# A change to a kernel

A Trainium2 kernel in raw Bass. Each change is traced through the code before it is run; then its result is given, and at the end why.

## The inputs

From the reference program:

~~~python
kernel_name = 'mk_decoder_postln_d1_seqx_r4_7a6b06'
~~~

The reference program's inputs, by name, type and shape:

~~~text
x: float32 [16, 256, 512]
ctx_2048: float32 [16, 256, 512]
L0_attn_Wq: float32 [512, 512]
L0_attn_Wk: float32 [512, 512]
L0_attn_Wv: float32 [512, 512]
L0_attn_Wo: float32 [512, 512]
L0_attn_lambda_q1: float32 [16]
L0_attn_lambda_k1: float32 [16]
L0_attn_lambda_q2: float32 [16]
L0_attn_lambda_k2: float32 [16]
L0_attn_subln_weight: float32 [32]
L0_xattn_Wq: float32 [256, 256]
L0_xattn_bq: float32 [256]
L0_xattn_Wk: float32 [256, 256]
L0_xattn_bk: float32 [256]
L0_xattn_Wv: float32 [256, 256]
L0_xattn_bv: float32 [256]
L0_xattn_Wo: float32 [256, 256]
L0_xattn_bo: float32 [256]
L0_ffn_W_up: float32 [2048, 512]
L0_ffn_W_gate: float32 [2048, 512]
L0_ffn_W_down: float32 [512, 2048]
~~~

## The kernel

This version passes the check below. Parts that the changes do not touch are left out, as marked.

~~~python
from contextlib import ExitStack
import concourse.bass as bass
from concourse import mybir
f32, f16, f8 = mybir.dt.float32, mybir.dt.float16, mybir.dt.float8e4
ALU, ACT, AX = mybir.AluOpType, mybir.ActivationFunctionType, mybir.AxisListType
P = 128
NB, T, D = 16, 256, 512
TB, KB = T // P, D // P
HEADS = 16
HD = D // HEADS // 2
NM = 2 * HEADS
CH = T
HC = CH // HEADS
E = 2048
EB = E // P
# ... lines 16 to 19 left out
W_UP = 256.0
P_SHIFT = 32.0
ROWS_A = 96
ROWS_B = 98
GROUPS = 8
GCOLS = 1024
CHUNK = 1024
# ... lines 27 to 71 stand in the diff
        for c in range(n + AV_LAG + 2):
            g = c // per + LOOK[st]
            if c < n:
                o.append(("S", st, c))
            o.extend(late.pop(c, []))
            if c < n and g < GROUPS:
                at = g * A_ITEMS[st] + (c % per) * share
                o.extend(("A", st, at + i) for i in range(share))
                if c % per == per - 1:
                    o.append(("TM", st, g))
                    late.setdefault(c + 1, []).append(("T", st, g))
# ... lines 83 to 90 stand in the diff
                if st == 1:
                    o.append(("AVE", 1, done))
                    if done % 4 == 3:
                        late.setdefault(c + 1, []).append(("R1", done // 4))
                        late.setdefault(c + 2, []).append(("R1N", done // 4))
                elif done % 4 == 3:
# ... lines 97 to 128 stand in the diff
assert len(B_ITEMS) % 2 == 0 and len(A_RING) % 2 == 0 and len(SUMS) % 2 == 0
LAST_IN_SLOT = {n: [s for s in B_ITEMS[n::2] if s[0] != "GAP"][-1] for n in range(2)}
# ... lines 131 to 139 stand in the diff
class Signal:
    def __init__(self, sem, keys, step=1, base=0):
        self.sem, self.step, self.keys, self.base = sem, step, list(keys), base
        self.place = {k: n + 1 for n, k in enumerate(self.keys)}
        assert len(self.place) == len(self.keys)
    def at(self, batch, key):
        return batch * (len(self.keys) * self.step) + (self.place[key] * self.step + self.base)
def decoder_kernel(nc, xT, x, ctx_in, wa, wx, w_ffn, sub_w, lam_in, b_qk, b_v, b_o, out):
    ctx = ExitStack()
    with ctx:
        def sb(name, shape, dt):
            return ctx.enter_context(nc.sbuf_tensor(name, shape, dt))
        def sem(name):
            return ctx.enter_context(nc.semaphore(name))
# ... lines 154 to 164 left out
        xr = area_act[:, 4096:5120].rearrange("p (b n) -> p b n", b=TB)
        x2 = area_act[:, 5120:6144].rearrange("p (b n) -> p b n", b=TB)
        attn = area_act[:, 6144:7168]
        work = area_act[:, 7168:8192]
# ... lines 169 to 175 left out
        act_h = sb("act_h", [P, 1024], f16)
        act_l = sb("act_l", [P, 1024], f16)
        ctx_h = sb("ctx_h", [P, 1024], f16)
        ctx_l = sb("ctx_l", [P, 1024], f16)
        qk_h = sb("qk_h", [P, 2048], f16)
        qk_l = sb("qk_l", [P, 2048], f16)
        sums = sb("sums", [P, 2, 1056], f32)
        v1 = sb("v1", [P, TB * HEADS, 65], f16)
        v2 = sb("v2", [P, KB * HEADS, 33], f16)
        fx_h = sb("fx_h", [P, 1024], f16)
        fx_l = sb("fx_l", [P, 1024], f16)
# ... lines 187 to 225 left out
        def bank_b(s):
            return ps_b[:, slot_b[s], :]
# ... lines 228 to 248 left out
        b_full = Signal(sem("b_full"), [s for s in B_ITEMS if s[0] not in FFN_KINDS and s[0] != "GAP"])
# ... lines 250 to 253 left out
        hi_done = Signal(sem("hi_done"), keys("XS", "CS", "QK", "VV", "V2", "K2", "AT", "X1", "Q2", "OT"))
        lo_done = Signal(sem("lo_done"), keys("XS", "CS", "QK", "VV", "V2", "K2", "AT", "X1", "Q2", "OT"))
        full_done = Signal(sem("full_done"), keys("V2", "K2", "Q2"))
        y_done = Signal(sem("y_done"), [("LN1",), ("LN2",)])
# ... lines 258 to 260 left out
        sub_dve = Signal(sem("sub_dve"), [s for s in keys("SUB") if not sub_on_pool(*s[1:])])
        max_split = Signal(sem("max_split"), keys("TM"))
        ms_done = Signal(sem("ms_done"), keys("R1"))
        rms_done = Signal(sem("rms_done"), keys("R1"))
        attn_done = Signal(sem("attn_done"), keys("R1N", "R2"))
        var_done = Signal(sem("var_done"), [("LN1",), ("LN2",)])
# ... lines 267 to 273 stand in the diff
        tanh_done = Signal(sem("tanh_done"), range(EB // 2))
        hid_done = Signal(sem("hid_done"), range(EB // 2))
        hid_hi = Signal(sem("hid_hi"), range(EB // 2))
        hid_lo = Signal(sem("hid_lo"), range(EB // 2))
        fy_done = Signal(sem("fy_done"), range(TB))
# ... lines 279 to 281 left out
        flink = Signal(sem("flink"), [(s, k) for s in FFN for k in range(LINKS.get(s[0], 0))])
        def cast_of(st, c):
            return (cast_act if cast_on_act(st, c) else cast_dve), ("CAST", st, c)
        def sub_of(st, c):
            return (sub_pool if sub_on_pool(st, c) else sub_dve), ("SUB", st, c)
# ... lines 287 to 301 stand in the diff
        def chunk_index(st, c):
            return c if st == 1 else CHUNKS[1] + c
        def chunk_before(st, c, n):
            i = chunk_index(st, c) - n
            if i < 0:
                i += len(chunks)
# ... lines 308 to 316 stand in the diff
                if s[0] not in FFN_KINDS:
                    attention(0, s)
            with eng.Fori(1, NB) as b:
                for s in ORDER:
                    if s[0] in FFN_KINDS:
                        feed_forward(b - 1, s)
                    else:
                        attention(b, s)
            for s in FFN:
                feed_forward(NB - 1, s)
        @block.sync
        def _(sp):
            sp.dma_start(raw[0], wa).then_inc(s_w[0], 16)
            sp.dma_start(raw[1][:, 0:2048], wx).then_inc(s_w[0], 16)
            sp.dma_start(sub_sb, sub_w).then_inc(s_const, 16)
            sp.dma_start(b_qk_sb, b_qk).then_inc(s_const, 16)
            sp.dma_start(b_o_sb, b_o).then_inc(s_const, 16)
            sp.dma_start(bv_row[:, :], b_v.partition_broadcast(P)).then_inc(s_const, 16)
            sp.dma_start(lam_sb[:, :], lam_in.partition_broadcast(P)).then_inc(s_const, 16)
            sp.dma_start(raw[2], w_ffn[2]).then_inc(s_w[3], 16)
            sp.wait_ge(s_set, 1)
            sp.dma_start(raw[0], w_ffn[0]).then_inc(s_w[1], 16)
            sp.wait_ge(s_set, 2)
            sp.dma_start(raw[1], w_ffn[1]).then_inc(s_w[2], 16)
# ... lines 341 to 347 stand in the diff
                elif s[0] == "LOADX":
                    wait_last(sp, norm_done, b, ("LN2",))
                    sp.dma_start(xr, x[b, :, :].rearrange("(k p) t -> p k t", p=P)).then_inc(x_in.sem, 16)
                elif s[0] == "QK":
                    i = s[1]
                    if i == 0:
                        wait_last(sp, b_full, b, ("S", 2, CHUNKS[2] - 1))
                        if isinstance(b, int):
                            sp.wait_ge(s_set_pool, 7)
                    sp.wait_ge(hi_done.sem, hi_done.at(b, s))
                    sp.wait_ge(lo_done.sem, lo_done.at(b, s))
                    for which, op in ((0, q_op), (1, k_op)):
                        for r, half in enumerate((qk_h, qk_l, qk_h, qk_l) if which == 0 else (qk_h, qk_l, qk_l, qk_h)):
                            src = half[:, i * 1024:(i + 1) * 1024].rearrange("p (c w t) -> p c w t", c=2, w=2)
                            sp.dma_start(op[16 * r:16 * r + 16, i * 4096:(i + 1) * 4096], src[:, :, which, :])\
                                .then_inc(ops1_in[i].sem, 16)
                elif s[0] == "Q2":
                    sp.wait_ge(hi_done.sem, hi_done.at(b, s))
                    sp.wait_ge(lo_done.sem, lo_done.at(b, s))
                    for r, half in enumerate((qk_h, qk_l, qk_h, qk_l)):
                        sp.dma_start(q_op[16 * r:16 * r + 16, :], half[:, 0:1024].rearrange("p (c t) -> p c t", c=2))\
                            .then_inc(ops2_in.sem, 16)
                elif s[0] == "AT":
                    sp.wait_ge(b_full.sem, b_full.at(b, ("S", 1, CHUNKS[1] - 1)))
                    for r, half in enumerate((ctx_h, ctx_l, ctx_l, ctx_h)):
                        sp.dma_start(k_op[16 * r:16 * r + 16, :], half[:, :].rearrange("p (c t) -> p c t", c=2))\
                            .then_inc(ops2_in.sem, 16)
                elif s[0] == "T":
                    st, g = s[1], s[2]
                    sp.wait_ge(a_free.sem, a_free.at(b, s))
                    sp.dma_start(q_op[96:98, g * GCOLS:(g + 1) * GCOLS], mrow[:, g % NG, :])\
                        .then_inc(max_in[g % NG].sem, 16)
            def feed_forward(b, s):
                if s[0] == "FN":
                    tb = s[1]
                    sp.wait_ge(f_out.sem, f_out.at(b, tb))
                    sp.dma_start(out[b, tb * P:(tb + 1) * P, :], x2[:, tb, :]).then_inc(stored.sem, 16)
            run(sp, attention, feed_forward)
            sp.wait_ge(stored.sem, stored.at(NB - 1, 1))
        @block.tensor
        def _(pe):
# ... lines 389 to 399 left out
            def b_slot(b, s):
                n, peeled, own = B_ITEMS.index(s), isinstance(b, int), s[0] in FFN_KINDS
                before = [t for t in B_ITEMS[n % 2:n:2] if t[0] != "GAP"]
                if peeled:
                    before = [t for t in before if (t[0] in FFN_KINDS) == own]
                if before:
                    signal, key = b_release(before[-1])
                    shift = (before[-1][0] not in FFN_KINDS) - (not own)
                    pe.wait_ge(signal.sem, signal.at(b + shift, key))
                elif own:
                    signal, key = b_release(LAST_IN_SLOT[n % 2])
                    pe.wait_ge(signal.sem, signal.at(b, key))
                else:
                    signal, key = b_release(LAST_IN_SLOT[n % 2])
                    wait_last(pe, signal, b, key)
            def a_slot(b, s):
                n = A_RING.index(s)
                if n >= 2:
                    pe.wait_ge(a_free.sem, a_free.at(b, A_RING[n - 2]))
                else:
# ... lines 420 to 429 stand in the diff
                        cb = 2 * s[1] + c
                        for w in range(2):
                            last = product(dst[:, c * 512 + w * 256:c * 512 + w * 256 + 256],
# ... lines 433 to 445 stand in the diff
                        last = product(dst[:, tb * 256:(tb + 1) * 256],
# ... lines 447 to 456 stand in the diff
                        last = product(dst[:, ob * 512:(ob + 1) * 512],
                                       lambda k: (wx_h[:, w, k, ob * P:(ob + 1) * P], wx_l[:, w, k, ob * P:(ob + 1) * P]),
                                       lambda k: (hi[:, k * D:(k + 1) * D], lo[:, k * D:(k + 1) * D]), TB)
                    last.then_inc(b_full.sem, 1)
                elif kind == "A":
# ... lines 462 to 478 left out
                elif kind == "T":
                    st, g = s[1], s[2]
                    a_slot(b, s)
                    pe.wait_ge(max_split.sem, max_split.at(b, ("TM", st, g)))
                    pe.transpose(bank_a(s).bitcast(f16)[0:16, 0:P], mhl[:, g % NG, :], ident16[:, :])\
                        .then_inc(a_full.sem, 1)
                elif kind == "S":
# ... lines 486 to 501 left out
                    last.then_inc(b_full.sem, 1)
                elif kind == "AV":
# ... lines 504 to 511 left out
                    if c == 0:
                        need = ("VV",) if st == 1 else ("V2",)
                        pe.wait_ge(hi_done.sem, hi_done.at(b, need))
                        pe.wait_ge(lo_done.sem, lo_done.at(b, need))
                    signal, key = cast_of(st, c)
                    pe.wait_ge(signal.sem, signal.at(b, key))
                    signal, key = sub_of(st, c)
                    pe.wait_ge(signal.sem, signal.at(b, key))
                    buf = chunk_index(st, c) % NPH
                    start = first
                    for j in range(2):
                        for tb in range(TB if st == 1 else KB):
                            for kb in range(TB if st == 1 else 1):
                                for part in (prob_hi, prob_lo):
                                    if st == 1:
                                        col, r = j * 512 + kb * T + tb * P, j * TB + tb
                                        rhs, width = v1[:, kb * HEADS + c, :], 65
                                    else:
                                        col, r = j * 512 + tb * P, ((c // 2) % 2) * KB + tb
                                        rhs, width = v2[:, (2 * (c % 2) + j) * HEADS + c // 2, :], 33
                                    last = pe.matmul(ps_v[:, r * width:(r + 1) * width], part[buf][:, col:col + P],
# ... lines 533 to 546 stand in the diff
                        last = product(dst[:, tb * 512:(tb + 1) * 512],
# ... lines 548 to 554 stand in the diff
                            last = pe.transpose(dst[:, cb * D + tb * P:cb * D + tb * P + P],
                                                attn[:, tb * CH + cb * P:tb * CH + cb * P + P], ident[:, :])
                    last.then_inc(b_full.sem, 1)
            def take_wait(dst):
# ... lines 559 to 565 stand in the diff
                    for k in range(KB):
                        for tb in range(TB):
# ... lines 568 to 574 stand in the diff
                        pe.wait_ge(fx_hi.sem, fx_hi.at(b, ("FT",)))
                    dst = bank_b(s)
                    take_wait(dst[:, 0:1])
                    for j in range(2):
                        e = 2 * s[1] + j
                        for w in range(2):
                            for k in range(KB):
                                for half in (fx_h, fx_l):
                                    last = pe.matmul(dst[:, (2 * j + w) * T:(2 * j + w + 1) * T],
                                                     w8[:, w, k * E + e * P:k * E + e * P + P],
                                                     half[:, k * T:(k + 1) * T],
                                                     start=k == 0 and half is fx_h, stop=k == KB - 1 and half is fx_l)
                    last.then_inc(f_full.sem, 1)
                elif kind == "DN":
                    tb, p = s[1], s[2]
                    n = EB // D_PARTS
                    if p == 0:
                        if tb == 1:
                            pe.wait_ge(fy_done.sem, fy_done.at(b, 0))
                        else:
                            pe.wait_ge(hid_hi.sem, hid_hi.at(b, EB // 2 - 1))
                            pe.wait_ge(hid_lo.sem, hid_lo.at(b, EB // 2 - 1))
# ... lines 597 to 606 left out
        def _(act):
            act.wait_ge(s_w[0], 32)
            act.wait_ge(s_const, 80)
            for w in range(4):
                src = raw[0][:, w * 2048:(w + 1) * 2048]
                dst = wa_h[:, w, :, :].rearrange("p k n -> p (k n)")
                if w == 3:
                    act.wait_ge(s_set_pool, 4)
                act.activation(dst, src, ACT.Copy, scale=sub_s if w == 3 else W_UP)
            act.activation(wx_h[:, :, :, :].rearrange("p w k n -> p (w k n)"), raw[1][:, 0:2048], ACT.Copy, scale=W_UP)\
                .then_inc(s_set_act, 1)
            act.wait_ge(s_set, 3)
            act.activation(lam2, lam2, ACT.Exp).then_inc(s_set_act, 1)
            def attention(b, s):
# ... lines 621 to 627 stand in the diff
                        wait_last(act, ops2_in, b, "x")
                        act.wait_ge(ctx_loaded.sem, ctx_loaded.at(b, "x"))
# ... lines 630 to 641 stand in the diff
                    act.activation(v2[:, :, 16:32], work.rearrange("p (h e) -> p h e", e=16), ACT.Copy)\
                        .then_inc(hi_done.sem, 1)
                elif kind in ("K2", "Q2"):
                    act.wait_ge(full_done.sem, full_done.at(b, s))
# ... lines 646 to 653 stand in the diff
                elif kind == "S":
                    st, c = s[1], s[2]
                    act.wait_ge(b_full.sem, b_full.at(b, s))
                    before, same = chunk_before(st, c, N32)
                    signal, key = sub_of(*before)
                    if same:
                        act.wait_ge(signal.sem, signal.at(b, key))
                    else:
                        wait_last(act, signal, b, key)
                    act.activation(prob32[chunk_index(st, c) % N32], bank_b(s), ACT.Exp, scale=SCALE)\
# ... lines 664 to 667 left out
                elif kind == "AVE":
# ... lines 669 to 677 left out
                    act.activation(sums[:, n % 2, (i % 4) * width:(i % 4 + 1) * width], ps_v[:, 0:width],
                                   ACT.Copy).then_inc(av_free.sem, 1)
            def cast_chunk(eng, b, st, c):
                eng.wait_ge(exp_done.sem, exp_done.at(b, ("S", st, c)))
                before, same = chunk_before(st, c, NPH)
                if same:
                    eng.wait_ge(av_full.sem, av_full.at(b, ("AV", *before)))
                else:
                    wait_last(eng, av_full, b, ("AV", *before))
                i = chunk_index(st, c)
# ... lines 688 to 698 stand in the diff
                elif s[0] == "UL":
                    e = s[1]
                    act.wait_ge(hid_done.sem, hid_done.at(b, e))
                    act.activation(hid_h[:, e * 512:(e + 1) * 512], hid32[:, e % 2, :, :].rearrange("p j t -> p (j t)"),
                                   ACT.Copy).then_inc(hid_hi.sem, 1)
            run(act, attention, feed_forward)
        @block.gpsimd
        def _(pool):
            pool.memset(small[:, 0:8], -0.5)
            pool.memset(ones, 1.0)
            pool.memset(v1[:, :, 64:65], 1.0).then_inc(stored.sem, 16)
# ... lines 710 to 717 left out
            pool.tensor_scalar(sub_s, sub_sb, W_UP * (1.0 - LAMBDA_INIT), None, ALU.mult).then_inc(s_set_pool, 1)
# ... lines 719 to 722 left out
            def attention(b, s):
                if s[0] == "SUB" and sub_on_pool(*s[1:]):
                    st, c = s[1], s[2]
                    signal, key = cast_of(st, c)
                    pool.wait_ge(signal.sem, signal.at(b, key))
                    i = chunk_index(st, c)
                    pool.tensor_tensor(prob_lo[i % NPH], prob32[i % N32], prob_hi[i % NPH], ALU.subtract)\
                        .then_inc(sub_pool.sem, 1)
                elif s[0] == "R1":
                    pool.wait_ge(ms_done.sem, ms_done.at(b, s))
                    pool.tensor_tensor(rrms[:, s[1] % 2, :], msq[:, :], neg_half, ALU.pow).then_inc(rms_done.sem, 1)
                elif s[0] == "LN1":
                    layer_power(b, s)
            def layer_power(b, s):
                pool.wait_ge(var_done.sem, var_done.at(b, s))
                pool.tensor_tensor(rstd[:, 0, :], var[:, 0, :], neg_half[:, 0:2], ALU.pow).then_inc(rstd_done.sem, 1)
# ... lines 739 to 748 left out
        def _(dve):
            steps = [0]
            def setup_step(ins):
                steps[0] += 1
                ins.then_inc(s_set, 1)
                dve.wait_ge(s_set, steps[0])
            dve.wait_ge(s_set_act, 1)
            for w in range(4):
                src = raw[0][:, w * 2048:(w + 1) * 2048]
                hi = wa_h[:, w, :, :].rearrange("p k n -> p (k n)")
                lo = wa_l[:, w, :, :].rearrange("p k n -> p (k n)")
# ... lines 760 to 768 left out
            def chained(ins):
                chain[0] += 1
                ins.then_inc(s_chain, 1)
# ... lines 772 to 793 left out
            def linked(b, s, k, ins, signal=None):
                signal = signal or link
                ins.then_inc(signal.sem, 1)
                dve.wait_ge(signal.sem, signal.at(b, (s, k)))
            def layer_norm(b, s, k0, src, part, blocks, signal, ready):
# ... lines 799 to 804 left out
                linked(b, s, k0 + 1, last, signal)
                dve.tensor_scalar(var[:, part, blocks[0]:blocks[-1] + 1], mv[:, part, blocks[0]:blocks[-1] + 1, 1],
                                  EPS, None, ALU.add).then_inc(ready.sem, 1)
            def attention(b, s):
                kind = s[0]
                if kind in ("XS", "CS", "AT", "OT", "X1", "K2", "Q2", "V2", "QK", "VV"):
                    n = lo_done.keys.index(s)
                    if n >= 1:
                        dve.wait_ge(lo_done.sem, lo_done.at(b, lo_done.keys[n - 1]))
# ... lines 814 to 829 stand in the diff
                    if kind == "XS":
                        ins = dve.tensor_tensor(act_l[:, :], attn, act_h[:, :], ALU.subtract)
                    elif kind == "CS":
# ... lines 833 to 842 stand in the diff
                                                ALU.subtract)
                    elif kind == "K2":
                        ins = dve.tensor_tensor(ctx_l[:, :], work, ctx_h[:, :], ALU.subtract)
# ... lines 846 to 852 stand in the diff
                    if kind == "X1":
                        dve.wait_ge(lo_done.sem, lo_done.at(b, s))
                        for tb in range(TB):
                            dve.tensor_scalar(xr[:, tb, :], xr[:, tb, :], b_o_sb[:, tb:tb + 1], None, ALU.add)
                elif kind == "A":
                    st, i = s[1], s[2]
                    g, n = divmod(i, A_ITEMS[st])
# ... lines 860 to 865 left out
                elif kind == "TM":
                    st, g = s[1], s[2]
                    dve.wait_ge(a_free.sem, a_free.at(b, ("A", st, (g + 1) * A_ITEMS[st] - 1)))
# ... lines 869 to 876 left out
                elif kind == "CAST" and not cast_on_act(*s[1:]):
                    st, c = s[1], s[2]
                    dve.wait_ge(exp_done.sem, exp_done.at(b, ("S", st, c)))
                    before, same = chunk_before(st, c, NPH)
                    if same:
                        dve.wait_ge(av_full.sem, av_full.at(b, ("AV", *before)))
                    else:
                        wait_last(dve, av_full, b, ("AV", *before))
                    i = chunk_index(st, c)
                    dve.tensor_copy(prob_hi[i % NPH], prob32[i % N32]).then_inc(cast_dve.sem, 1)
                elif kind == "SUB" and not sub_on_pool(*s[1:]):
                    st, c = s[1], s[2]
                    signal, key = cast_of(st, c)
                    dve.wait_ge(signal.sem, signal.at(b, key))
# ... lines 891 to 893 left out
                elif kind == "R1":
                    q = s[1]
                    if q == 0:
                        dve.wait_ge(lo_done.sem, lo_done.at(b, ("K2",)))
                    dve.wait_ge(av_free.sem, av_free.at(b, ("AVE", 1, 4 * q + 3)))
                    src = sums[:, SUMS.index(s) % 2, 0:1040].rearrange("p (r e) -> p r e", e=65)
# ... lines 900 to 904 left out
                    dve.tensor_tensor(avr, src[:, :, 0:32], src[:, :, 32:64], ALU.add).then_inc(sums_read.sem, 1)
# ... lines 906 to 908 left out
                    dst = attn_heads(q)
# ... lines 910 to 914 left out
                elif kind == "R1N":
                    q = s[1]
                    dve.wait_ge(rms_done.sem, rms_done.at(b, ("R1", q)))
                    dst = attn_heads(q)
                    dve.tensor_tensor(dst, dst, rrms[:, q % 2, :].rearrange("p (t h) -> p t h", t=TB).unsqueeze(3)
                                      .to_broadcast([P, TB, 4, 32]), ALU.mult).then_inc(attn_done.sem, 1)
                elif kind == "R2":
                    half = s[1]
                    if half == 0:
                        dve.wait_ge(lo_done.sem, lo_done.at(b, ("Q2",)))
# ... lines 925 to 927 left out
                    src = sums[:, SUMS.index(s) % 2, :].rearrange("p (r e) -> p r e", e=33)
                    r = rec[:, :]
                    linked(b, s, 0, dve.reciprocal(r, src[:, :, 32]))
                    dve.tensor_tensor(av.rearrange("p (r e) -> p r e", e=16), src[:, :, 0:16], src[:, :, 16:32], ALU.add)\
                        .then_inc(sums_read.sem, 1)
                    dve.wait_ge(sums_read.sem, sums_read.at(b, s))
                    dst = attn.rearrange("p (t h e) -> p t h e", t=KB, h=HEADS)[:, :, 8 * half:8 * half + 8, :]
                    dve.tensor_tensor(dst, av.rearrange("p (h t e) -> p t h e", h=8, t=KB),
                                      r.rearrange("p (h t) -> p t h", h=8).unsqueeze(3).to_broadcast([P, KB, 8, 16]),
                                      ALU.mult).then_inc(attn_done.sem, 1)
# ... lines 938 to 945 stand in the diff
                                                    scalar=1 / W_UP, in1=xr[:, tb, :], op0=ALU.mult, op1=ALU.add)
# ... lines 947 to 956 stand in the diff
                last.then_inc(norm_done.sem, 1)
            def attn_heads(q):
                return attn.rearrange("p (t h e) -> p t h e", t=TB, h=HEADS)[:, :, 4 * q:4 * q + 4, :]
            def feed_forward(b, s):
# ... lines 961 to 969 stand in the diff
                    if e >= 2:
                        dve.wait_ge(hid_lo.sem, hid_lo.at(b, e - 2))
                    linked(b, s, 0, dve.scalar_tensor_tensor(out=hid32[:, e % 2, :, :], in0=tanh_b[:, :, :], scalar=1.0,
                                                             in1=up_of(s), op0=ALU.add, op1=ALU.mult), flink)
                    dve.scalar_tensor_tensor(out=hid32[:, e % 2, :, :], in0=gate_of(s), scalar=1.0 / 16,
                                             in1=hid32[:, e % 2, :, :], op0=ALU.mult, op1=ALU.mult)\
                        .then_inc(hid_done.sem, 1)
                elif kind == "UL":
                    e = s[1]
                    dve.wait_ge(hid_hi.sem, hid_hi.at(b, e))
                    dve.tensor_tensor(hid_l[:, e * 512:(e + 1) * 512], hid32[:, e % 2, :, :].rearrange("p j t -> p (j t)"),
                                      hid_h[:, e * 512:(e + 1) * 512], ALU.subtract).then_inc(hid_lo.sem, 1)
# ... lines 982 to 988 left out
                elif kind == "FN":
                    tb = s[1]
                    dve.wait_ge(frstd_done.sem, frstd_done.at(b, tb))
                    dve.tensor_scalar(x2[:, tb, :], x2[:, tb, :], mv[:, 1, tb, 0:1], rstd[:, 1, tb:tb + 1],
                                      ALU.subtract, ALU.mult).then_inc(f_out.sem, 1)
            run(dve, attention, feed_forward)
def kernel(**inputs):
# ... lines 996 to 1029 left out
    args = [nc.dram_tensor(f"in_{k}", v.shape, f32, kind="ExternalInput").ap() for k, v in arrays.items()]
    args.append(nc.dram_tensor("out_0", (NB, T, D), f32, kind="ExternalOutput").ap())
# ... lines 1032 to 1034 left out
~~~

## The check

Each version is built for the chip and then run in the instruction-level simulator with its race detector on. The run must end, and the outputs must be finite and agree with the reference within bounds. A version can fail by a data race, a semaphore race, a deadlock, NaN or inf, wrong values, a read of memory that it has not written, or a refusal by the build. The simulator fills memory that was never written with NaN and refuses most reads of bytes that still belong to an earlier tile. The race detector takes semaphore waits and drains, with what follows from them, as order. Queue order serves between TensorE's matmuls and transposes, except in the row-tile case below; on another engine it does not order a compute instruction's write after an earlier compute instruction's read, whatever the distance. It also counts as data races, when nothing orders them, two engines on one PSUM bank and 32-partition quadrant, reads included; two matmuls from different row tiles of one tiling mode into one bank and quadrant; and two Pool instructions in which different Q7 cores both read or both write the same 16 partitions, the cores being counted from each operand's start partition. A wait on an engine's compute instruction covers its earlier compute instructions. Most reads of SBUF or PSUM bytes last written under another tensor's name are refused, padding included.

## Change 1, to the kernel above

~~~diff
--- before.py
+++ after.py
@@ -27,45 +27,41 @@
 A_ITEMS = {1: NM // GROUPS, 2: HEADS * KB // GROUPS}
 CHUNKS = {1: NM // 2, 2: HEADS * 2}
 PER_GROUP = {s: CHUNKS[s] // GROUPS for s in (1, 2)}
+FILLS = {1: {17: 1, 19: 1}, 2: {4: 1, 8: 1, 12: 1, 16: 1, 20: 1, 24: 1, 32: 1}}
 LOOK = {1: 3, 2: 2}
 NG = 4
 N32, NPH = 4, 4
 AV_LAG = 3
 D_PARTS = 4
-def ffn_steps():
-    steps = [("LN2",), ("FT",)]
+def product_of(s):
+    return (s[0] + "P", *s[1:])
+def ffn_units():
+    out = [[("LN2",)], [("LN2N",)], [("FTP",)], [("FT",)]]
     for e in range(EB // 2):
-        steps.append(("UG", e))
-        if e >= 1:
-            steps.append(("UL", e - 1))
-    steps.append(("UL", EB // 2 - 1))
+        out.append([("UGP", e)])
+        out.append([("UG", e)] + ([("UL", e - 1)] if e >= 1 else []))
+    out[-1].append(("UL", EB // 2 - 1))
     for tb in range(TB):
         for p in range(D_PARTS):
-            steps.append(("DN", tb, p))
+            out.append([("DN", tb, p)])
             if tb == 1 and p == 1:
-                steps.append(("FN", 0))
-        steps.append(("FV", tb))
-    steps.append(("FN", 1))
-    return steps
-FFN = ffn_steps()
-def units(steps):
-    out = []
-    for s in steps:
-        if s[0] in ("LN2", "FT", "UG", "DN"):
-            out.append([])
-        out[-1].append(s)
+                out[-1].append(("FN", 0))
+        out[-1].append(("FV", tb))
+    out[-1].append(("FN", 1))
     return out
+FFN = [s for u in ffn_units() for s in u]
 def batch_order():
-    o, left = [], units(FFN)
-    def fill(n=1):
-        for _ in range(min(n, len(left))):
+    o, left = [], ffn_units()
+    def ffn(n=1):
+        for _ in range(n):
             o.extend(left.pop(0))
-    def attention(st, before, every):
-        for g in range(LOOK[st]):
-            o.extend(("A", st, g * A_ITEMS[st] + i) for i in range(A_ITEMS[st]))
-            o.append(("TM", st, g))
-            fill(before[g])
-            o.append(("T", st, g))
+    def group(st, g, between):
+        o.extend(("A", st, g * A_ITEMS[st] + i) for i in range(A_ITEMS[st]))
+        o.append(("TM", st, g))
+        for s in between:
+            o.append(s) if isinstance(s, tuple) else ffn(s)
+        o.append(("T", st, g))
+    def attention(st, fills):
         n, per = CHUNKS[st], PER_GROUP[st]
         share = A_ITEMS[st] // per
         late = {}
@@ -83,8 +79,7 @@
             if 1 <= c <= n:
                 o.append(("CAST", st, c - 1))
                 o.append(("SUB", st, c - 1))
-            if c in every:
-                fill()
+            ffn(fills.get(c, 0))
             done = c - AV_LAG
             if 0 <= done < n:
                 o.append(("AV", st, done))
@@ -97,32 +92,43 @@
                     o.append(("AVE", 2, done // 4))
                     if done % 16 == 15:
                         late.setdefault(c + 1, []).append(("R2", done // 16))
-        if late:
-            fill()
-        for k in sorted(late):
-            o.extend(late[k])
-    o += [("LOAD",), ("CS",), ("V2",), ("XS",)]
-    fill()
-    o += [("LOADX",), ("QK", 0), ("K2",), ("QK", 1)]
-    fill()
-    o += [("VV",)]
-    fill(1)
-    attention(1, (1, 0, 0), (6, 12))
-    o.append(("AT",))
-    fill(1)
-    o.append(("OP",))
+    o.extend([("LOAD",), ("CS",), ("V2P",), ("XS",)])
+    ffn()
+    o.extend([("QKP", 0), ("V2",)])
+    ffn()
+    o.extend([("LOADX",), ("QKP", 1), ("QK", 0), ("VVP",), ("QK", 1)])
+    group(1, 0, [("K2P",), ("VV",)])
+    ffn()
+    group(1, 1, [("K2",), 1])
+    ffn()
+    if LOOK[1] > 2:
+        group(1, 2, [])
+    ffn()
+    attention(1, FILLS[1])
+    o.extend([("ATP",), ("AT",)])
+    ffn()
+    o.append(("OPP",))
+    ffn(1)
     o.append(("LN1",))
-    fill(2)
-    o.append(("X1",))
-    o.append(("Q2",))
-    fill(1)
-    attention(2, (1, 0), (4, 8, 12, 16, 20, 24, 28, 31))
-    o += [("OT",), ("GAP",), ("OP2",)]
-    assert not left, left
+    ffn(1)
+    o.append(("LN1N",))
+    ffn(2)
+    o.extend([("X1",), ("Q2P",), ("Q2",)])
+    ffn(3)
+    group(2, 0, [2])
+    for g in range(1, LOOK[2]):
+        group(2, g, [1])
+    ffn()
+    attention(2, FILLS[2])
+    o.extend([("OTP",), ("OT",)])
+    ffn(len(left))
+    o.append(("OP2P",))
     return o
 ORDER = batch_order()
 FFN_KINDS = {s[0] for s in FFN}
-B_ITEMS = [s for s in ORDER if s[0] in ("QK", "VV", "V2", "K2", "S", "AT", "OP", "Q2", "OT", "OP2", "FT", "UG", "GAP")]
+B_ITEMS = [s for s in ORDER if s[0][-1] == "P" or s[0] == "S"]
+if len(B_ITEMS) % 2:
+    B_ITEMS.insert(B_ITEMS.index(("OP2P",)), ("GAP",))
 A_RING = [s for s in ORDER if s[0] in ("A", "T")]
 AV_RING = [s for s in ORDER if s[0] == "AVE"]
 SUMS = [("R1", q) for q in range(4)] + [("R2", h) for h in range(2)]
@@ -131,9 +137,9 @@
 assert all(s[0] not in FFN_KINDS for s in LAST_IN_SLOT.values())
 LINKS = {"TM": 1, "R1": 6, "R2": 1, "LN1": 2, "LN2": 2, "UG": 1, "FV": 2}
 def cast_on_act(st, c):
-    return True
+    return c < 10 if st == 1 else c % 4 != 1
 def sub_on_pool(st, c):
-    return c % 4 != 3
+    return c % 4 != 3 if c < (10 if st == 1 else 24) else c % 2 == 0
 def sums_item(ave):
     _, st, i = ave
     return ("R1", i // 4) if st == 1 else ("R2", i // 4)
@@ -267,7 +273,7 @@
         rstd_done = Signal(sem("rstd_done"), [("LN1",), ("LN2",)])
         norm_done = Signal(sem("norm_done"), [("LN1",), ("LN2",)])
         link = Signal(sem("link"), [(s, k) for s in ORDER if s[0] not in FFN_KINDS for k in range(LINKS.get(s[0], 0))])
-        f_full = Signal(sem("f_full"), [s for s in FFN if s[0] in ("FT", "UG")])
+        f_full = Signal(sem("f_full"), [s for s in FFN if s[0] in ("FTP", "UGP")])
         down_full = Signal(sem("down_full"), range(TB))
         fx_hi = Signal(sem("fx_hi"), [("FT",)])
         fx_lo = Signal(sem("fx_lo"), [("FT",)])
@@ -287,15 +293,16 @@
         def b_release(s):
             if s[0] == "S":
                 return exp_done, s
-            if s[0] in ("V2", "K2", "Q2"):
-                return full_done, s
-            if s[0] in ("OP", "OP2"):
-                return y_done, ("LN1",) if s[0] == "OP" else ("LN2",)
-            if s[0] == "FT":
-                return fx_lo, s
-            if s[0] == "UG":
-                return hid_done, s[1]
-            return lo_done, s
+            taken = (s[0][:-1], *s[1:])
+            if taken[0] in ("V2", "K2", "Q2"):
+                return full_done, taken
+            if taken[0] in ("OP", "OP2"):
+                return y_done, ("LN1",) if taken[0] == "OP" else ("LN2",)
+            if taken[0] == "FT":
+                return fx_lo, taken
+            if taken[0] == "UG":
+                return hid_done, taken[1]
+            return lo_done, taken
         def wait_last(eng, signal, batch, key):
             if not isinstance(batch, int) or batch > 0:
                 eng.wait_ge(signal.sem, signal.at(batch - 1, key))
@@ -308,9 +315,9 @@
                 return (chunks[i][1], chunks[i][2]), False
             return (chunks[i][1], chunks[i][2]), True
         def up_of(s):
-            return bank_b(s).rearrange("p (j w t) -> p j w t", j=2, w=2)[:, :, 0, :]
+            return bank_b(product_of(s)).rearrange("p (j w t) -> p j w t", j=2, w=2)[:, :, 0, :]
         def gate_of(s):
-            return bank_b(s).rearrange("p (j w t) -> p j w t", j=2, w=2)[:, :, 1, :]
+            return bank_b(product_of(s)).rearrange("p (j w t) -> p j w t", j=2, w=2)[:, :, 1, :]
         block = ctx.enter_context(nc.Block())
         def run(eng, attention, feed_forward):
             for s in ORDER:
@@ -341,7 +348,7 @@
             sp.wait_ge(s_set, 5)
             def attention(b, s):
                 if s[0] == "LOAD":
-                    wait_last(sp, b_full, b, ("OT",))
+                    wait_last(sp, b_full, b, ("OTP",))
                     sp.dma_start(attn.rearrange("p (k t) -> p k t", k=KB), xT[b, :, :, :]).then_inc(xt_in.sem, 16)
                     sp.dma_start(work.rearrange("p (k t) -> p k t", k=TB),
                                  ctx_in[b, :, :].rearrange("(k p) t -> p k t", p=P)).then_inc(ctx_loaded.sem, 16)
@@ -420,10 +427,10 @@
                     wait_last(pe, a_free, b, A_RING[n - 2])
             def attention(b, s):
                 kind = s[0]
-                if kind in ("QK", "VV", "V2", "K2", "AT", "OP", "Q2", "OT", "OP2", "S"):
+                if kind[-1] == "P" or kind == "S":
                     b_slot(b, s)
                     dst = bank_b(s)
-                if kind == "QK":
+                if kind == "QKP":
                     pe.wait_ge(lo_done.sem, lo_done.at(b, ("XS",)))
                     pe.wait_ge(hi_done.sem, hi_done.at(b, ("XS",)))
                     for c in range(2):
@@ -433,13 +440,13 @@
                                            lambda k: (wa_h[:, w, k, cb * P:(cb + 1) * P], wa_l[:, w, k, cb * P:(cb + 1) * P]),
                                            lambda k: (act_h[:, k * T:(k + 1) * T], act_l[:, k * T:(k + 1) * T]), KB)
                     last.then_inc(b_full.sem, 1)
-                elif kind == "VV":
+                elif kind == "VVP":
                     for tb in range(TB):
                         last = product(dst[:, tb * 512:(tb + 1) * 512],
                                        lambda k: (act_h[:, k * T + tb * P:k * T + tb * P + P], act_l[:, k * T + tb * P:k * T + tb * P + P]),
                                        lambda k: (wa_h[:, 2, k, :], wa_l[:, 2, k, :]), KB)
                     last.then_inc(b_full.sem, 1)
-                elif kind == "V2":
+                elif kind == "V2P":
                     pe.wait_ge(lo_done.sem, lo_done.at(b, ("CS",)))
                     pe.wait_ge(hi_done.sem, hi_done.at(b, ("CS",)))
                     for tb in range(KB):
@@ -447,10 +454,10 @@
                                        lambda k: (ctx_h[:, k * D + tb * P:k * D + tb * P + P], ctx_l[:, k * D + tb * P:k * D + tb * P + P]),
                                        lambda k: (wx_h[:, 2, k, :], wx_l[:, 2, k, :]), TB)
                     last.then_inc(b_full.sem, 1)
-                elif kind in ("K2", "Q2", "OP2"):
-                    w, hi, lo = {"K2": (1, ctx_h, ctx_l), "Q2": (0, act_h, act_l), "OP2": (3, act_h, act_l)}[kind]
-                    if kind != "K2":
-                        src = ("X1",) if kind == "Q2" else ("OT",)
+                elif kind in ("K2P", "Q2P", "OP2P"):
+                    w, hi, lo = {"K2P": (1, ctx_h, ctx_l), "Q2P": (0, act_h, act_l), "OP2P": (3, act_h, act_l)}[kind]
+                    if kind != "K2P":
+                        src = ("X1",) if kind == "Q2P" else ("OT",)
                         pe.wait_ge(lo_done.sem, lo_done.at(b, src))
                         pe.wait_ge(hi_done.sem, hi_done.at(b, src))
                     for ob in range(TB):
@@ -533,14 +540,14 @@
                                                      rhs, start=start, stop=True, skip_group_check=True)
                                     start = False
                     last.then_inc(av_full.sem, 1)
-                elif kind == "AT":
+                elif kind == "ATP":
                     pe.wait_ge(attn_done.sem, attn_done.at(b, ("R1N", 3)))
                     for cb in range(KB):
                         for tb in range(TB):
                             last = pe.transpose(dst[:, cb * T + tb * P:cb * T + tb * P + P],
                                                 attn[:, tb * D + cb * P:tb * D + cb * P + P], ident[:, :])
                     last.then_inc(b_full.sem, 1)
-                elif kind == "OP":
+                elif kind == "OPP":
                     pe.wait_ge(lo_done.sem, lo_done.at(b, ("AT",)))
                     pe.wait_ge(hi_done.sem, hi_done.at(b, ("AT",)))
                     for tb in range(TB):
@@ -548,7 +555,7 @@
                                        lambda k: (act_h[:, k * T + tb * P:k * T + tb * P + P], act_l[:, k * T + tb * P:k * T + tb * P + P]),
                                        lambda k: (wa_h[:, 3, k, :], wa_l[:, 3, k, :]), KB)
                     last.then_inc(b_full.sem, 1)
-                elif kind == "OT":
+                elif kind == "OTP":
                     pe.wait_ge(attn_done.sem, attn_done.at(b, ("R2", 1)))
                     for cb in range(TB):
                         for tb in range(KB):
@@ -559,7 +566,7 @@
                 pe.matmul(dst, ident16[:, :], ident16[:, 0:1], start=True, stop=True)
             def feed_forward(b, s):
                 kind = s[0]
-                if kind == "FT":
+                if kind == "FTP":
                     b_slot(b, s)
                     pe.wait_ge(norm_done.sem, norm_done.at(b, ("LN2",)))
                     dst = bank_b(s)
@@ -568,7 +575,7 @@
                             last = pe.transpose(dst[:, k * T + tb * P:k * T + tb * P + P],
                                                 x2[:, tb, k * P:(k + 1) * P], ident[:, :])
                     last.then_inc(f_full.sem, 1)
-                elif kind == "UG":
+                elif kind == "UGP":
                     b_slot(b, s)
                     if s[1] == 0:
                         pe.wait_ge(fx_lo.sem, fx_lo.at(b, ("FT",)))
@@ -621,7 +628,7 @@
                 kind = s[0]
                 if kind in ("XS", "CS"):
                     if kind == "XS":
-                        wait_last(act, b_full, b, ("OP2",))
+                        wait_last(act, b_full, b, ("OP2P",))
                         act.wait_ge(xt_in.sem, xt_in.at(b, "x"))
                         dst, src = act_h, attn
                     else:
@@ -630,12 +637,12 @@
                         dst, src = ctx_h, work
                     act.activation(dst[:, :], src, ACT.Copy).then_inc(hi_done.sem, 1)
                 elif kind == "QK":
-                    act.wait_ge(b_full.sem, b_full.at(b, s))
-                    act.activation(qk_h[:, s[1] * 1024:(s[1] + 1) * 1024], bank_b(s), ACT.Copy, scale=1 / W_UP)\
+                    act.wait_ge(b_full.sem, b_full.at(b, product_of(s)))
+                    act.activation(qk_h[:, s[1] * 1024:(s[1] + 1) * 1024], bank_b(product_of(s)), ACT.Copy, scale=1 / W_UP)\
                         .then_inc(hi_done.sem, 1)
                 elif kind == "VV":
-                    act.wait_ge(b_full.sem, b_full.at(b, s))
-                    act.activation(v1[:, :, 32:64], bank_b(s).rearrange("p (h e) -> p h e", e=32), ACT.Copy,
+                    act.wait_ge(b_full.sem, b_full.at(b, product_of(s)))
+                    act.activation(v1[:, :, 32:64], bank_b(product_of(s)).rearrange("p (h e) -> p h e", e=32), ACT.Copy,
                                    scale=1 / W_UP).then_inc(hi_done.sem, 1)
                 elif kind == "V2":
                     act.wait_ge(full_done.sem, full_done.at(b, s))
@@ -646,8 +653,8 @@
                     dst = ctx_h[:, :] if kind == "K2" else qk_h[:, 0:1024]
                     act.activation(dst, work, ACT.Copy).then_inc(hi_done.sem, 1)
                 elif kind in ("AT", "OT"):
-                    act.wait_ge(b_full.sem, b_full.at(b, s))
-                    act.activation(act_h[:, :], bank_b(s), ACT.Copy).then_inc(hi_done.sem, 1)
+                    act.wait_ge(b_full.sem, b_full.at(b, product_of(s)))
+                    act.activation(act_h[:, :], bank_b(product_of(s)), ACT.Copy).then_inc(hi_done.sem, 1)
                 elif kind == "X1":
                     act.wait_ge(norm_done.sem, norm_done.at(b, ("LN1",)))
                     act.activation(act_h[:, :], xr.rearrange("p b n -> p (b n)"), ACT.Copy).then_inc(hi_done.sem, 1)
@@ -688,11 +695,11 @@
                 return eng.activation(prob_hi[i % NPH], prob32[i % N32], ACT.Copy)
             def feed_forward(b, s):
                 if s[0] == "FT":
-                    act.wait_ge(f_full.sem, f_full.at(b, s))
-                    act.activation(fx_h[:, :], bank_b(s), ACT.Copy).then_inc(fx_hi.sem, 1)
+                    act.wait_ge(f_full.sem, f_full.at(b, product_of(s)))
+                    act.activation(fx_h[:, :], bank_b(product_of(s)), ACT.Copy).then_inc(fx_hi.sem, 1)
                 elif s[0] == "UG":
                     e = s[1]
-                    act.wait_ge(f_full.sem, f_full.at(b, s))
+                    act.wait_ge(f_full.sem, f_full.at(b, product_of(s)))
                     if e >= 1:
                         act.wait_ge(hid_done.sem, hid_done.at(b, e - 1))
                     act.activation(tanh_b[:, :, :], up_of(s), ACT.Tanh, scale=half_sc[:, 0:1]).then_inc(tanh_done.sem, 1)
@@ -814,16 +821,16 @@
                     else:
                         wait_last(dve, lo_done, b, lo_done.keys[-1])
                     if kind in ("K2", "Q2"):
-                        dve.wait_ge(b_full.sem, b_full.at(b, s))
+                        dve.wait_ge(b_full.sem, b_full.at(b, product_of(s)))
                         for ob in range(TB):
                             i = ob + (TB if kind == "K2" else 0)
-                            last = dve.tensor_scalar(work[:, ob * 512:(ob + 1) * 512], bank_b(s)[:, ob * 512:(ob + 1) * 512],
+                            last = dve.tensor_scalar(work[:, ob * 512:(ob + 1) * 512], bank_b(product_of(s))[:, ob * 512:(ob + 1) * 512],
                                                      1 / W_UP, b_qk_sb[:, i:i + 1], ALU.mult, ALU.add)
                         last.then_inc(full_done.sem, 1)
                     elif kind == "V2":
-                        dve.wait_ge(b_full.sem, b_full.at(b, s))
+                        dve.wait_ge(b_full.sem, b_full.at(b, product_of(s)))
                         dve.scalar_tensor_tensor(
-                            out=work.rearrange("p (k n) -> p k n", k=KB), in0=bank_b(s).rearrange("p (k n) -> p k n", k=KB),
+                            out=work.rearrange("p (k n) -> p k n", k=KB), in0=bank_b(product_of(s)).rearrange("p (k n) -> p k n", k=KB),
                             scalar=1 / W_UP, in1=bv_row[:, :].unsqueeze(1).to_broadcast([P, KB, CH]),
                             op0=ALU.mult, op1=ALU.add).then_inc(full_done.sem, 1)
                     dve.wait_ge(hi_done.sem, hi_done.at(b, s))
@@ -833,10 +840,10 @@
                         ins = dve.tensor_tensor(ctx_l[:, :], work, ctx_h[:, :], ALU.subtract)
                     elif kind == "QK":
                         cols = slice(s[1] * 1024, (s[1] + 1) * 1024)
-                        ins = dve.scalar_tensor_tensor(out=qk_l[:, cols], in0=bank_b(s), scalar=1 / W_UP,
+                        ins = dve.scalar_tensor_tensor(out=qk_l[:, cols], in0=bank_b(product_of(s)), scalar=1 / W_UP,
                                                        in1=qk_h[:, cols], op0=ALU.mult, op1=ALU.subtract)
                     elif kind == "VV":
-                        ins = dve.scalar_tensor_tensor(out=v1[:, :, 0:32], in0=bank_b(s).rearrange("p (h e) -> p h e", e=32),
+                        ins = dve.scalar_tensor_tensor(out=v1[:, :, 0:32], in0=bank_b(product_of(s)).rearrange("p (h e) -> p h e", e=32),
                                                        scalar=1 / W_UP, in1=v1[:, :, 32:64], op0=ALU.mult, op1=ALU.subtract)
                     elif kind == "V2":
                         ins = dve.tensor_tensor(v2[:, :, 0:16], work.rearrange("p (h e) -> p h e", e=16), v2[:, :, 16:32],
@@ -846,7 +853,7 @@
                     elif kind == "Q2":
                         ins = dve.tensor_tensor(qk_l[:, 0:1024], work, qk_h[:, 0:1024], ALU.subtract)
                     elif kind in ("AT", "OT"):
-                        ins = dve.tensor_tensor(act_l[:, :], bank_b(s), act_h[:, :], ALU.subtract)
+                        ins = dve.tensor_tensor(act_l[:, :], bank_b(product_of(s)), act_h[:, :], ALU.subtract)
                     else:
                         ins = dve.tensor_tensor(act_l[:, :], xr.rearrange("p b n -> p (b n)"), act_h[:, :], ALU.subtract)
                     ins.then_inc(lo_done.sem, 1)
@@ -938,8 +945,10 @@
                 elif kind == "LN1":
                     dve.wait_ge(x_in.sem, x_in.at(b, "x"))
                     block_norm(b, s)
+                elif kind == "LN1N":
+                    block_scale(b, s)
             def block_norm(b, s):
-                item, signal = (("OP",), link) if s[0] == "LN1" else (("OP2",), flink)
+                item, signal = (("OPP",), link) if s[0] == "LN1" else (("OP2P",), flink)
                 dve.wait_ge(b_full.sem, b_full.at(b, item))
                 for tb in range(TB):
                     last = dve.scalar_tensor_tensor(out=xr[:, tb, :], in0=bank_b(item)[:, tb * 512:(tb + 1) * 512],
@@ -947,10 +956,11 @@
                 last.then_inc(y_done.sem, 1)
                 dve.wait_ge(y_done.sem, y_done.at(b, s))
                 layer_norm(b, s, 0, xr, 0, (0, 1), signal, var_done)
-                dve.wait_ge(rstd_done.sem, rstd_done.at(b, s))
-                if s[0] == "LN2":
+            def block_scale(b, s):
+                dve.wait_ge(rstd_done.sem, rstd_done.at(b, (s[0][:-1],)))
+                if s[0] == "LN2N":
                     wait_last(dve, stored, b, 1)
-                dst = xr if s[0] == "LN1" else x2
+                dst = xr if s[0] == "LN1N" else x2
                 for tb in range(TB):
                     last = dve.tensor_scalar(dst[:, tb, :], xr[:, tb, :], mv[:, 0, tb, 0:1], rstd[:, 0, tb:tb + 1],
                                              ALU.subtract, ALU.mult)
@@ -961,9 +971,11 @@
                 kind = s[0]
                 if kind == "LN2":
                     block_norm(b, s)
+                elif kind == "LN2N":
+                    block_scale(b, s)
                 elif kind == "FT":
                     dve.wait_ge(fx_hi.sem, fx_hi.at(b, s))
-                    dve.tensor_tensor(fx_l[:, :], bank_b(s), fx_h[:, :], ALU.subtract).then_inc(fx_lo.sem, 1)
+                    dve.tensor_tensor(fx_l[:, :], bank_b(product_of(s)), fx_h[:, :], ALU.subtract).then_inc(fx_lo.sem, 1)
                 elif kind == "UG":
                     e = s[1]
                     dve.wait_ge(tanh_done.sem, tanh_done.at(b, e))
~~~

### Trace

1. Hunks in order.
- Schedule: `ffn_steps`/`units` become `ffn_units`; matrix products get their own step (suffix "P"); LN2 and LN1 are split into statistics and `LN2N`/`LN1N`; `FILLS` places the units; the `late` flush is dropped; GAP moves into `B_ITEMS`.
- `cast_on_act`, `sub_on_pool`: some casts and subtractions move to DVE.
- `f_full`, `b_release`, `up_of`, `gate_of`: keyed by the product step.
- SP: `LOAD` waits on OTP. PE: product kinds renamed.
- ACT and DVE: wait on and read `product_of(s)`.
- `block_norm` is cut into `block_norm` and `block_scale`; it touches xr, x2, mv, rstd and norm_done.

2. Are all FFN units emitted exactly once? There are 4 + 16 + 8 = 28 units. Calls: after XS 1, after V2 2, after group(1,0) 3, inside group(1,1) 4, after it 5, after group(1,2) 6, fills 17 and 19 make 8, after AT 9, after OPP 10, after LN1 11, after LN1N 13, after Q2 16, group(2,0) 18, group(2,1) 19, then 20, seven fills 27, and `ffn(len(left))` 1. No pop hits an empty list and nothing is left.

3. Is anything left in `late`? For stage 1, done=15 falls at c=18, so R1 is due at 19 and R1N at 20; the loop ends at c=20. For stage 2, done=31 falls at c=34, R2 at 35, with c reaching 36. T(g) is due by c+1. `late` is empty without a flush.

4. B_ITEMS: V2P 0, QKP0 1, QKP1 2, VVP 3, K2P 4, FTP 5, UGP0 6, S1 7..22, UGP1 23, ATP 24, UGP2 25, OPP 26, UGP3 27, UGP4 28, Q2P 29, UGP5 30, UGP6 31, UGP7 32, S2 33..64, OTP 65. That with OP2P is 67, odd, so GAP takes 66 and OP2P 67: 68 items. LAST_IN_SLOT is S2 31 and OP2P, neither in FFN_KINDS. The asserts hold.

5. Can a product wait on a taker that stands later in ORDER? Index 2 waits on V2 (before it). 3 waits on QK0, emitted just before VVP. 4 waits on QK1, emitted before group(1,0). 5 waits on VV, inside that group. 6 waits on K2, inside group(1,1). S1 0 waits on FT, S1 1 on UG0, both earlier. 25 waits on 23 (UG1 at c=19). 27 waits on UG2, before LN1. 28 waits on y_done of LN1. 29 waits on UG3. 30 waits on UG4. 31 waits on Q2. 32 waits on UG5. 33 waits on UG6 and 34 on UG7. 67 waits on OT. Every taker comes first, so no cycle forms through these slots.

6. Batch shifts. FTP in the loop runs as batch b-1; its predecessor VVP gives shift 1, so it waits at b. S1 0 after FTP gets shift -1. Peeled batch 0: S1 0 falls back on VVP, S1 1 on K2P, Q2P on S1 14 (index 21), S2 1 on OPP. Trailing FFN: FTP waits on y_done LN2 of batch 15, UGP0 on exp S2 31, UGP1 on FT, UGP4 on UG0, UGP6 on UG3, UGP7 on UG5. The trailing order emits each UG before the next UGP, so all are reachable.

7. Engine walk at the head of a batch. DVE runs CS, XS, LN2, V2, LN2N, QK0, QK1, A/TM, VV, then K2, FT. LN2 waits only on OP2P of the previous batch. QKP0 waits on y_done LN2, which precedes V2 on DVE. LN2N waits on rstd_done from Pool; Pool's multiply work there depends on var_done alone. PE: A(group 0) needs the QK 0 loads, whose hi and lo parts need QKP0, earlier on PE. PE transposes T(1,0) after TM, which stands before VV on DVE. No cycle.

8. Is `work` overwritten while still read? V2 on DVE first waits `lo_done` of XS, now the previous key; XS waited hi_done XS, which covers ACT's earlier CS copy. K2 waits `lo_done` of VV, which follows V2's hi and lo. R1 at q=0 still waits `lo_done` K2. Closed.

9. Does the AT load still see K2's finished ctx_h and ctx_l? Formerly K2 stood before QK1, whose SP waits covered it; now K2 follows VV, and SP at AT waits only `b_full` of S1 15. PE's S1 15 waits exp_done S1 13, an ACT instruction after ACT's K2 copy. For ctx_l, exp S1 7 waits `sub_dve` of chunk 3 (3%4==3), after DVE's K2 subtraction; S1 9 waits on exp S1 7. The wait on a later instruction covers the earlier one, in batch 0 too. The order holds transitively.

10. xr and x2 across the split. LN2 ends with `ready` to Pool; LN2N does `dve.wait_ge(rstd_done.sem, rstd_done.at(b, (s[0][:-1],)))`, and "LN2N"[:-1] is "LN2". `norm_done` is now incremented by block_scale only, LN1N and LN2N alternating. LOADX is emitted after LN2N and waits norm_done, so it cannot overwrite xr early. x2 waits `stored` of the batch before. LN1N scales xr in place after the statistics, which `linked` waited for. X1 waits norm_done LN1. No other part-0 norm runs between a pair, so mv and rstd[:,0] survive.

11. New DVE casts: st 1 c≥10, st 2 c%4==1. Chunk 10: it waits exp_done and `av_full` of chunk 6, then writes prob_hi[2]; AV 6 had waited cast and sub of 6, so old readers are done. The subtraction waits `cast_of`, which names cast_dve. Exp of chunk 14 overwrites prob32[2] after `sub_of` chunk 10 (Pool, 10%2==0), which waited the cast. Chunk 11: cast and sub both on DVE, with a semaphore wait between them. prob_lo's reuse is covered through the cast's av_full wait. `cast_act`/`cast_dve` key lists are left out; their use in `cast_of` needs the same predicate. tensor_copy SBUF to SBUF on DVE is legal.

12. Could exp, cast and AV stall one another? At step c the order is S c, CAST c-1, SUB c-1, AV c-3. S c needs SUB c-4 and CAST c-1 needs AV c-5, both emitted in earlier steps. No cycle.

13. PSUM banks. The two takers of a bank are ordered: DVE's QK, VV, AT and FT subtractions wait hi_done or fx_hi; UG's DVE part follows tanh_done, as the wait around `hid_done` printing shows. PE reuses a slot only after lo_done, full_done, y_done, fx_lo or hid_done, each the last read. The Trainium skill's PSUM page makes same-bank, same-quadrant overlap an error; here different slots are used concurrently, and 1024 fp32 columns fill two whole banks each.

14. FFN buffers. tanh_b at e=0: UGP0 waits fx_lo, a DVE instruction after the old UG7 read. hid32 waits hid_lo(e-2), and UL(e-2) stands in unit UG(e-1). DN(0,0) at c=4 follows UL7. fx_h and hid_h writes follow f_full of the new batch, after PE's old reads. FV0 at c=16 precedes DN(1,0), which waits fy_done 0. FV1 follows DN(1,3), after OT and before OP2P.

15. Signal counts: lo_done and hi_done keys, built by `keys` from left-out lines, should follow ORDER as ACT and DVE execute it: CS, XS, V2, QK0, QK1, VV, K2, AT, X1, Q2, OT. b_full follows B_ITEMS and PE order. f_full is FTP then UGP 0..7. link and flink follow ORDER and FFN.

16. Weighing: no fault found. The riskiest new access is the AT load of ctx_h and ctx_l after K2's move; it is closed by the exp waits in `b_slot` and by `signal, key = sub_of(*before)`. What remains is in the left-out key lists. The forecast is a pass.

Verdict before the run: it passes the check (chance of passing: 85 in 100).

### Result

The version passed the check.

## Why change 1 passed

A near version deadlocked:

~~~text
DeadlockException: Deadlock detected!
simulate(): machine quiescent with 11 timeline(s) still parked — deadlock:
  Core 0: PE waits for DVE, DVE waits for PE.
  The program has branches, so an instruction said to be still to come may never run.
  Core 0: PE is stuck at I-3328 (Matmult, kernel.py:505): hid_done (Sem150) is 7 and must be >= 8. DVE I-7070 (TensorScalarPtr, kernel.py:985) adds 1 on each pass of its loop, and DVE is stuck in that loop at I-7629; 15 more instructions would add to it.
[cut]
~~~

From that version to this one:

~~~diff
--- before.py
+++ after.py
@@ -28,5 +28,5 @@
 CHUNKS = {1: NM // 2, 2: HEADS * 2}
 PER_GROUP = {s: CHUNKS[s] // GROUPS for s in (1, 2)}
-FILLS = {1: {17: 1, 19: 1}, 2: {3: 1, 8: 1, 13: 1, 18: 1, 23: 1, 28: 1, 34: 1}}
+FILLS = {1: {17: 1, 19: 1}, 2: {4: 1, 8: 1, 12: 1, 16: 1, 20: 1, 24: 1, 32: 1}}
 LOOK = {1: 3, 2: 2}
 NG = 4
@@ -119,4 +119,5 @@
     for g in range(1, LOOK[2]):
         group(2, g, [1])
+    ffn()
     attention(2, FILLS[2])
     o.extend([("OTP",), ("OT",)])
~~~

The schedule could most easily have broken at the slot of `("S", 2, 1)`. Counting `B_ITEMS`, `("UGP", 7)` is item 32 and `("S", 2, 1)` item 34, so inside the loop the S product waits, through `b_slot` and `return hid_done, taken[1]`, for UG 7 of the batch before. In batch 1 that is hid_done 8.

The rule comes from the code: each engine follows `ORDER`, so the taker of a product must stand before the product that reuses its slot if an engine that runs the taker would otherwise first meet an item that needs that product or later PE work. The calls up to `group(2, g, [1])` emit 19 units, ending with `("UGP", 7)`. The bare `ffn()` before `attention(2, FILLS[2])` emits unit 20, which holds `("UG", 7)`.

The near version lacks that call and first fills at c = 3. There `("S", 2, 1)`, at c = 1, stands two steps before `("UG", 7)`, the taker that it waits for. The message agrees: PE waits for hid_done 8 at 7, and DVE, which would add the eighth, is stuck in its loop. The wait behind DVE's stop is likely that of `("A", 2, 18)`, DVE's next item after `("S", 2, 1)` in the order, which needs PE; its DVE lines are left out. ACT's `("S", 2, 1)` exponential also stands before UG 7's tanh, so moving casts back to ACT would not free it (not run). The `FILLS` edit keeps seven fills and moves six of them.

On a chip. No chip run of this version is shown, and a pass in the simulator leaves that open.

The trace in hindsight. The forecast was right. Steps 2 and 5 decided it: 20 units before stage 2, then "33 waits on UG6 and 34 on UG7", with every taker earlier. That is the wait the near version got stuck on. Recounted: 28 units, 68 items and the listed slot waits hold.

Step 7 is wrong in "Pool's multiply work": the printed operation there is `ALU.pow`; the conclusion stands. Step 13's list of the signals that free a slot omits `exp_done`, which `b_release` returns for every S item. Step 16 ranked the AT load as riskiest, while the near run failed at the slot wait of step 5.

Step 15 rested on the left-out `keys` helper, step 11 on the left-out `cast_act` and `cast_dve` lists, and step 7 partly on Pool's left-out feed-forward lines. The pass settles those doubts for the simulator.

To carry over. When a product and its taker become separate schedule steps, find for each reuse of a slot the earlier item's taker and check that it stands in the order before the reusing product, counting the interleaved units up to that point.
